# A change to a kernel

A Trainium2 kernel in raw Bass. Each change is traced through the code before it is run; then its result is given, and at the end why.

## The inputs

The reference program's inputs, by name, type and shape:

~~~text
dense_ctx: float32 [1024, 16]
ids: int32 [1024, 39]
tbl_0: float32 [12500, 16]
tbl_1: float32 [125000, 16]
tbl_2: float32 [1250, 16]
tbl_3: float32 [1250, 16]
tbl_4: float32 [125000, 16]
tbl_5: float32 [1250, 16]
tbl_6: float32 [1000, 16]
tbl_7: float32 [12500, 16]
tbl_8: float32 [12500, 16]
tbl_9: float32 [1000, 16]
tbl_10: float32 [1250, 16]
tbl_11: float32 [12500, 16]
tbl_12: float32 [1250, 16]
tbl_13: float32 [12500, 16]
tbl_14: float32 [125000, 16]
tbl_15: float32 [1250, 16]
tbl_16: float32 [12500, 16]
tbl_17: float32 [12500, 16]
tbl_18: float32 [1000, 16]
tbl_19: float32 [1000, 16]
tbl_20: float32 [1000, 16]
tbl_21: float32 [125000, 16]
tbl_22: float32 [1250, 16]
tbl_23: float32 [1000, 16]
tbl_24: float32 [12500, 16]
tbl_25: float32 [125000, 16]
tbl_26: float32 [1000, 16]
tbl_27: float32 [12500, 16]
tbl_28: float32 [125000, 16]
tbl_29: float32 [1250, 16]
tbl_30: float32 [1250, 16]
tbl_31: float32 [125000, 16]
tbl_32: float32 [1000, 16]
tbl_33: float32 [12500, 16]
tbl_34: float32 [125000, 16]
tbl_35: float32 [1250, 16]
tbl_36: float32 [1250, 16]
tbl_37: float32 [1000, 16]
tbl_38: float32 [1000, 16]
W_top1: float32 [272, 512]
b_top1: float32 [512]
W_top2: float32 [512, 256]
b_top2: float32 [256]
W_top3: float32 [256, 1]
L0_rec_w0: float32 [39, 39, 128]
L0_rec_w1: float32 [39, 64, 128]
L0_rec_w2: float32 [39, 64, 128]
L0_rec_b0: float32 [128]
L0_rec_b1: float32 [128]
L0_rec_b2: float32 [128]
~~~

## The kernel

This version passes the check below.

~~~python
from contextlib import ExitStack
import numpy as np
import concourse.bass as bass
from concourse import mybir
BATCH, FIELDS, DIM, DENSE = 1024, 39, 16, 16
SIZE = 128
HALF = SIZE // 2
HID1, HID2 = 512, 256
SAMPLES = 32
COLS = SAMPLES * DIM
TILES = BATCH // SAMPLES
DISTANCES = FIELDS // 2 + 1
BLOCKS = 3
SPREAD = -(-DISTANCES // BLOCKS)
OWN_ROWS = FIELDS + 1
PAIR_ROWS = BLOCKS * OWN_ROWS
L0_TAIL = (BLOCKS - 1) * OWN_ROWS
REPEATS = 3
SCRATCH_ROWS = OWN_ROWS + REPEATS * FIELDS
CHUNKS = 20
PAIRS = CHUNKS // 2
QUAD = 4
QUADS = CHUNKS // QUAD
GATHER = 128
GATHERS = OWN_ROWS * SAMPLES // GATHER
GATHERED_RING = 4
KINDS = {1: "PDPDPDPWWW", 2: "WPDPWPDPDP"}
LAG = 3
VECTOR_LAG = 2
ALL = [(la, j) for la in (1, 2) for j in range(PAIRS)]
KEPT = [(la, j) for la, j in ALL if KINDS[la][j] != "D"]
PASSING = [(la, j) for la, j in ALL if KINDS[la][j] == "D"]
SPLIT = [(la, j) for la, j in ALL if KINDS[la][j] != "W"]
KEPT_RING, PASSING_RING, HIGH_RING, LOW_RING = 4, 2, 4, 4
BATCHES = [(0, 8), (8, 16), (16, 24), (24, 31), (31, 32)]
BATCH_MAX = max(b - a for a, b in BATCHES) * SAMPLES
HALVES = HID1 // 256
def of_kind(la, kinds):
    return [j for j in range(PAIRS) if KINDS[la][j] in kinds]
def tensor_steps(la):
    out = []
    for j in range(PAIRS + LAG):
        if j < PAIRS:
            out.append(("first", j))
        if j >= LAG and KINDS[la][j - LAG] != "W":
            out.append(("low", j - LAG))
    return out
STEPS = {la: tensor_steps(la) for la in (1, 2)}
def slot(users, ring, k, what):
    return (len(users) * k + users.index(what)) % ring
def user_before(users, ring, k, what):
    tile, n = divmod(len(users) * k + users.index(what) - ring, len(users))
    return (tile, *users[n]) if tile >= 0 else None
def batch_of(k):
    return next(b for b, (first, end) in enumerate(BATCHES) if first <= k < end)
def build(nc, dense, ids, base, table, w0_fwd, w0_rev, w1_split, w1_whole, w2_split, w2_whole, w_top1, w_top2, columns, out):
    f32, f32r, i32 = mybir.dt.float32, mybir.dt.float32r, mybir.dt.int32
    ACT, ALU, AX = mybir.ActivationFunctionType, mybir.AluOpType, mybir.AxisListType
    with ExitStack() as ctx:
        def sb(name, shape, dt=f32):
            return ctx.enter_context(nc.sbuf_tensor(name, shape, dt))
        def ps(name, shape):
            return ctx.enter_context(nc.psum_tensor(name, shape, f32))
        def sem(name):
            return ctx.enter_context(nc.semaphore(name))
        n_split = {la: len(of_kind(la, "PD")) for la in (1, 2)}
        n_whole = {la: len(of_kind(la, "W")) for la in (1, 2)}
        index_sb = sb("index_sb", [GATHER, TILES * GATHERS], i32)
        base_sb = sb("base_sb", [GATHER, TILES * GATHERS], i32)
        w0_sb = sb("w0_sb", [PAIR_ROWS, SPREAD, SIZE])
        w_high = {la: sb(f"w{la}_high", [128, 2 * n_split[la], SIZE], f32r) for la in (1, 2)}
        w_low = {la: sb(f"w{la}_low", [128, 2 * n_split[la], SIZE], f32r) for la in (1, 2)}
        w_whole = {la: sb(f"w{la}_whole", [128, 2 * n_whole[la], SIZE]) for la in (1, 2)}
        columns_sb = sb("columns_sb", [128, 3 + HID1 // 128 + 2 * (HID2 // 128)])
        bias_sb = columns_sb[:, 0:3]
        bias_top1_sb = columns_sb[:, 3:3 + HID1 // 128]
        bias_top2_sb = columns_sb[:, 3 + HID1 // 128:3 + HID1 // 128 + HID2 // 128]
        top3_sb = columns_sb[:, 3 + HID1 // 128 + HID2 // 128:]
        top1_sb = sb("top1_sb", [128, 2, HID1])
        top1_dense_sb = sb("top1_dense_sb", [DENSE, HID1])
        top2_sb = sb("top2_sb", [128, HID1 // 128, HID2])
        dense_sb = sb("dense_sb", [DENSE, BATCH])
        left_sb = sb("left_sb", [128, 2, COLS])
        right_sb = sb("right_sb", [128, 2, SPREAD, COLS])
        gathered = sb("gathered", [GATHER, GATHERED_RING, GATHERS, DIM])
        x0_rows = sb("x0_rows", [128, CHUNKS, COLS])
        kept = sb("kept", [128, KEPT_RING, 2, COLS])
        high = sb("high", [128, HIGH_RING, 2, COLS], f32r)
        low = sb("low", [128, LOW_RING, 2, COLS], f32r)
        direct01 = sb("direct01", [128, 2, COLS])
        direct2 = sb("direct2", [128, COLS])
        features = sb("features", [128, 2, 2, BATCH_MAX])
        hidden1 = sb("hidden1", [128, HID1 // 128, BATCH_MAX])
        hidden2 = sb("hidden2", [128, HID2 // 128, BATCH_MAX])
        y_sb = sb("y_sb", [1, BATCH])
        z_ps = ps("z_ps", [128, 3, COLS])
        passing_ps = ps("passing_ps", [128, PASSING_RING, 2, COLS])
        spare_ps = ps("spare_ps", [128, 1, COLS])
        x0t = nc.dram_tensor("x0t", (TILES, SCRATCH_ROWS * SAMPLES, DIM), f32, kind="Internal").ap()
        s_ids = sem("ids_loaded")
        s_index = sem("index_ready")
        s_w0 = sem("w0_loaded")
        s_wsplit = sem("split_weights_loaded")
        s_wwhole = sem("whole_weights_loaded")
        s_columns = sem("columns_loaded")
        s_top = sem("top_weights_loaded")
        s_w0_ready = sem("w0_ready")
        s_w_high = sem("high_weights_ready")
        s_w_low = sem("low_weights_ready")
        s_gathered = [sem(f"rows_gathered{n}") for n in range(GATHERED_RING)]
        s_written = sem("rows_written_to_scratch")
        s_repeated = sem("rows_repeated")
        s_sides = [sem(f"sides_loaded{n}") for n in range(2)]
        s_x0 = [sem(f"x0_rows_spread{q}") for q in range(QUADS)]
        s_left = sem("left_in_psum")
        s_prod = {la: sem(f"products{la}_ready") for la in (0, 1, 2)}
        s_high = {la: sem(f"high{la}_ready") for la in (1, 2)}
        s_low_vector = {la: sem(f"low{la}_ready_from_vector") for la in (1, 2)}
        s_low_gpsimd = {la: sem(f"low{la}_ready_from_gpsimd") for la in (1, 2)}
        s_mm = {la: sem(f"contract_steps{la}") for la in (0, 1, 2)}
        s_z = {la: sem(f"z{la}_taken") for la in (0, 1, 2)}
        s_sum = sem("sums_ready")
        s_h1 = sem("hidden1_contracted")
        s_h1r = sem("hidden1_ready")
        s_h2 = sem("hidden2_contracted")
        s_h2r = sem("hidden2_ready")
        s_y = sem("y_contracted")
        s_yr = sem("y_ready")
        s_stored = sem("y_stored")
        def bank(role, k):
            return z_ps[:, (("xk", "sum", "other").index(role) + 2 * k) % 3, :]
        def step_done(k, la, kind, j):
            return len(STEPS[la]) * k + STEPS[la].index((kind, j)) + 1
        def high_done(k, la, j):
            return n_split[la] * k + of_kind(la, "PD").index(j) + 1
        def low_done(k, la, j):
            kind = KINDS[la][j]
            done = s_low_gpsimd if kind == "P" else s_low_vector
            return done[la], len(of_kind(la, kind)) * k + of_kind(la, kind).index(j) + 1
        def product_of(k, la, j):
            if KINDS[la][j] == "D":
                return passing_ps[:, slot(PASSING, PASSING_RING, k, (la, j)), :, :]
            return kept[:, slot(KEPT, KEPT_RING, k, (la, j)), :, :]
        def high_of(k, la, j):
            return high[:, slot(SPLIT, HIGH_RING, k, (la, j)), :, :]
        def low_of(k, la, j):
            return low[:, slot(SPLIT, LOW_RING, k, (la, j)), :, :]
        stage = kept[:, :, :, :].rearrange("p r n c -> p (r n c)")
        split_stage = {1: stage[:, 0:2 * n_split[1] * SIZE], 2: stage[:, 2 * n_split[1] * SIZE:2 * (n_split[1] + n_split[2]) * SIZE]}
        block = ctx.enter_context(nc.Block())
        @block.sync
        def _(sp):
            def rows_of(k, first, end):
                return x0t[k, first * SAMPLES:end * SAMPLES, :].rearrange("r d -> (r d)")
            def store(k):
                n = k % GATHERED_RING
                sp.wait_ge(s_gathered[n], 16 * GATHERS * (k // GATHERED_RING + 1))
                sp.dma_start(rows_of(k, 0, OWN_ROWS).rearrange("(p x) -> p x", p=GATHER),
                             gathered[:, n, :, :].rearrange("p g d -> p (g d)")).then_inc(s_written, 16)
            def repeat(k):
                sp.wait_ge(s_written, 16 * (k + 1))
                piece = FIELDS * COLS // 16
                after, once = rows_of(k, OWN_ROWS, SCRATCH_ROWS), rows_of(k, 1, OWN_ROWS)
                sp.dma_start(bass.AP(after.tensor, after.offset, [[piece, 16], [FIELDS * COLS, REPEATS], [1, piece]]),
                             bass.AP(once.tensor, once.offset, [[piece, 16], [0, REPEATS], [1, piece]])).then_inc(s_repeated, 16)
            def sides(k):
                sp.wait_ge(s_repeated, 16 * (k + 1))
                if k >= 2:
                    sp.wait_ge(s_mm[0], k - 1)
                for n in range(BLOCKS):
                    part = slice(OWN_ROWS * n, OWN_ROWS * (n + 1))
                    sp.dma_start(left_sb[part, k % 2, :], rows_of(k, 0, OWN_ROWS).rearrange("(h c) -> h c", c=COLS)).then_inc(s_sides[k % 2], 16)
                start = rows_of(k, 0, SCRATCH_ROWS)
                windows = bass.AP(start.tensor, start.offset, [[COLS, 128], [BLOCKS * COLS, SPREAD], [1, COLS]])
                sp.dma_start(right_sb[:, k % 2, :, :], windows).then_inc(s_sides[k % 2], 16)
            def spread(k, q):
                if k > 0:
                    sp.wait_ge(s_prod[2], PAIRS * (k - 1) + 2 * q + 2)
                for a in range(2):
                    h = 2 * QUAD * q + QUAD * a
                    sp.dma_start(x0_rows[HALF * a:HALF * (a + 1), QUAD * q:QUAD * (q + 1), :].rearrange("p c s -> p (c s)"),
                                 rows_of(k, h, h + QUAD).unsqueeze(0).broadcast_to([HALF, QUAD * COLS])).then_inc(s_x0[q], 16)
            sp.dma_start(index_sb[:, :], ids).then_inc(s_ids, 16)
            sp.dma_start(base_sb[:, :], base).then_inc(s_ids, 16)
            sp.dma_start(w0_sb[:, :, :].rearrange("p c s -> p (c s)"), w0_fwd).then_inc(s_w0, 16)
            rev = x0_rows[0:PAIR_ROWS, :, :].rearrange("p c s -> p (c s)")[:, 0:SPREAD * SIZE]
            sp.dma_start(rev, w0_rev).then_inc(s_w0, 16)
            sp.dma_start(columns_sb[:, :], columns).then_inc(s_columns, 16)
            sp.dma_start(split_stage[1], w1_split).then_inc(s_wsplit, 16)
            sp.dma_start(split_stage[2], w2_split).then_inc(s_wsplit, 16)
            sp.dma_start(w_whole[1][:, :, :].rearrange("p c s -> p (c s)"), w1_whole).then_inc(s_wwhole, 16)
            sp.dma_start(w_whole[2][:, :, :].rearrange("p c s -> p (c s)"), w2_whole).then_inc(s_wwhole, 16)
            store(0)
            repeat(0)
            sides(0)
            sp.wait_ge(s_w0_ready, 1)
            for q in range(QUADS):
                spread(0, q)
            store(1)
            repeat(1)
            sides(1)
            sp.dma_start(top1_sb[0:HALF, 0, :], w_top1[HALF:SIZE, :]).then_inc(s_top, 16)
            sp.dma_start(top1_sb[HALF:SIZE, 0, :], w_top1[0:HALF, :]).then_inc(s_top, 16)
            sp.dma_start(top1_sb[:, 1, :], w_top1[SIZE:2 * SIZE, :]).then_inc(s_top, 16)
            sp.dma_start(top1_dense_sb[:, :], w_top1[2 * SIZE:, :]).then_inc(s_top, 16)
            sp.dma_start(top2_sb[:, :, :], w_top2.rearrange("(m p) n -> p m n", p=128)).then_inc(s_top, 16)
            sp.dma_start(dense_sb[:, :], dense).then_inc(s_top, 16)
            store(2)
            repeat(2)
            for k in range(TILES):
                if k + 2 < TILES:
                    sides(k + 2)
                if k + 3 < TILES:
                    store(k + 3)
                    repeat(k + 3)
                if k + 1 < TILES:
                    for q in range(QUADS):
                        spread(k + 1, q)
            sp.wait_ge(s_yr, len(BATCHES))
            sp.dma_start(out.rearrange("b one -> one b"), y_sb[:, :]).then_inc(s_stored, 16)
            sp.wait_ge(s_stored, 16)
        @block.gpsimd
        def _(pool):
            def gather(k, g):
                if k >= TILES:
                    return
                n = k % GATHERED_RING
                at = GATHERS * k + g
                if g == 0 and k >= GATHERED_RING:
                    pool.wait_ge(s_written, 16 * (k - GATHERED_RING + 1))
                nc.gpsimd.indirect_dma_start(
                    out=gathered[:, n, g, :], out_offset=None, in_=table,
                    in_offset=bass.IndirectOffsetOnAxis(ap=index_sb[:, at:at + 1], axis=0),
                ).then_inc(s_gathered[n], 16)
            def subtract(k, la, j):
                pool.wait_ge(s_high[la], high_done(k, la, j))
                before = user_before(SPLIT, LOW_RING, k, (la, j))
                if before:
                    pool.wait_ge(s_mm[before[1]], step_done(before[0], before[1], "low", before[2]))
                nc.gpsimd.tensor_tensor(low_of(k, la, j), product_of(k, la, j), high_of(k, la, j).bitcast(f32),
                                        ALU.subtract).then_inc(s_low_gpsimd[la], 1)
            pool.wait_ge(s_index, 1)
            for k in range(4):
                for g in range(GATHERS):
                    gather(k, g)
            for k in range(TILES):
                g = 0
                for la in (1, 2):
                    for j in of_kind(la, "P"):
                        subtract(k, la, j)
                        gather(k + 4, g)
                        g += 1
                for g in range(g, GATHERS):
                    gather(k + 4, g)
        @block.tensor
        def _(pe):
            def contract0(k):
                if k >= TILES:
                    return
                pe.wait_ge(s_prod[0], 2 * (k + 1))
                if k >= 2:
                    pe.wait_ge(s_z[2], k - 1)
                z = bank("xk", k)
                for c in range(SPREAD):
                    rows = PAIR_ROWS if c < SPREAD - 1 else L0_TAIL
                    last = nc.tensor.matmul(z, w0_sb[0:rows, c, :], right_sb[0:rows, k % 2, c, :],
                                            start=(c == 0), stop=(c == SPREAD - 1))
                last.then_inc(s_mm[0], 1)
            def rows_in(j, n):
                return HALF if 2 * j + n == CHUNKS - 1 else 128
            def first(k, la, j):
                z = bank("sum", k)
                if j == 0:
                    if la == 1 and k > 0:
                        pe.wait_ge(s_prod[2], PAIRS * k)
                    if la == 2:
                        pe.wait_ge(s_z[1], 3 * (k + 1))
                ends = STEPS[la][-1] == ("first", j)
                if KINDS[la][j] == "W":
                    pe.wait_ge(s_prod[la], PAIRS * k + j + 1)
                    i = of_kind(la, "W").index(j)
                    for n in range(2):
                        p = rows_in(j, n)
                        last = nc.tensor.matmul(z, w_whole[la][0:p, 2 * i + n, :], product_of(k, la, j)[0:p, n, :],
                                                start=(j == 0 and n == 0), stop=(ends and n == 1))
                else:
                    pe.wait_ge(s_high[la], high_done(k, la, j))
                    i = of_kind(la, "PD").index(j)
                    for n in range(2):
                        p = rows_in(j, n)
                        moving = high_of(k, la, j)[0:p, n, :]
                        nc.tensor.matmul(z, w_high[la][0:p, 2 * i + n, :], moving, start=(j == 0 and n == 0), stop=False)
                        last = nc.tensor.matmul(z, w_low[la][0:p, 2 * i + n, :], moving, start=False, stop=False)
                last.then_inc(s_mm[la], 1)
            def second(k, la, j):
                if k < 0 or KINDS[la][j] == "W":
                    return
                z = bank("sum", k)
                ends = STEPS[la][-1] == ("low", j)
                pe.wait_ge(*low_done(k, la, j))
                i = of_kind(la, "PD").index(j)
                for n in range(2):
                    p = rows_in(j, n)
                    last = nc.tensor.matmul(z, w_high[la][0:p, 2 * i + n, :], low_of(k, la, j)[0:p, n, :],
                                            start=False, stop=(ends and n == 1))
                last.then_inc(s_mm[la], 1)
            def columns_of(b):
                return (BATCHES[b][1] - BATCHES[b][0]) * SAMPLES
            def mlp1(b, half):
                n = columns_of(b)
                if half == 0:
                    pe.wait_ge(s_sum, 2 * BATCHES[b][1])
                    pe.wait_ge(s_prod[0], 2 * min(BATCHES[b][1] + 3, TILES))
                    if b == 0:
                        pe.wait_ge(s_top, 6 * 16)
                else:
                    pe.wait_ge(s_h1r, 4 * b + 2)
                first_column = BATCHES[b][0] * SAMPLES
                for i in range(2):
                    cols = slice((2 * half + i) * 128, (2 * half + i + 1) * 128)
                    z = spare_ps[:, 0, 256 * i:256 * i + n]
                    nc.tensor.matmul(z, top1_sb[:, 0, cols], features[:, b % 2, 0, 0:n], start=True, stop=False)
                    nc.tensor.matmul(z, top1_sb[:, 1, cols], features[:, b % 2, 1, 0:n], start=False, stop=False)
                    last = nc.tensor.matmul(z, top1_dense_sb[:, cols], dense_sb[:, first_column:first_column + n], start=False, stop=True)
                last.then_inc(s_h1, 1)
            def mlp2(b):
                n = columns_of(b)
                pe.wait_ge(s_h1r, 4 * b + 4)
                for m in range(HID2 // 128):
                    for c in range(HID1 // 128):
                        last = nc.tensor.matmul(spare_ps[:, 0, 256 * m:256 * m + n], top2_sb[:, c, m * 128:(m + 1) * 128], hidden1[:, c, 0:n],
                                                start=(c == 0), stop=(c == HID1 // 128 - 1))
                last.then_inc(s_h2, 1)
            def mlp3(b):
                n = columns_of(b)
                pe.wait_ge(s_h2r, 2 * b + 2)
                for c in range(HID2 // 128):
                    last = nc.tensor.matmul(spare_ps[0:1, 0, 0:n], top3_sb[:, c:c + 1], hidden2[:, c, 0:n],
                                            start=(c == 0), stop=(c == HID2 // 128 - 1))
                last.then_inc(s_y, 1)
            def period(k):
                ended = [b for b, (_, end) in enumerate(BATCHES) if end == k]
                for j in range(PAIRS):
                    first(k, 1, j)
                    if j < LAG:
                        second(k - 1, 2, PAIRS - LAG + j)
                    else:
                        second(k, 1, j - LAG)
                for j in range(PAIRS - LAG, PAIRS):
                    second(k, 1, j)
                contract0(k + 1)
                for j in range(PAIRS):
                    first(k, 2, j)
                    if j >= LAG:
                        second(k, 2, j - LAG)
                    for b in ended:
                        if j == 2:
                            mlp1(b, 0)
                        if j == 4:
                            mlp1(b, 1)
                        if j == 6:
                            mlp2(b)
                        if j == 8:
                            mlp3(b)
            pe.wait_ge(s_w0_ready, 1)
            contract0(0)
            pe.wait_ge(s_w_low, 2)
            pe.wait_ge(s_wwhole, 2 * 16)
            for k in range(TILES):
                period(k)
            for j in range(PAIRS - LAG, PAIRS):
                second(TILES - 1, 2, j)
            b = len(BATCHES) - 1
            mlp1(b, 0)
            mlp1(b, 1)
            mlp2(b)
            mlp3(b)
        @block.vector
        def _(dve):
            def product(k, la, j):
                if la == 1 and j % 2 == 0:
                    dve.wait_ge(s_x0[j // 2], 2 * 16 * (k + 1))
                if j == 0:
                    dve.wait_ge(s_z[la - 1], 3 * k + 3 if la == 1 else 3 * k + 2)
                if KINDS[la][j] == "D":
                    before = user_before(PASSING, PASSING_RING, k, (la, j))
                    if before:
                        dve.wait_ge(*low_done(*before))
                else:
                    before = user_before(KEPT, KEPT_RING, k, (la, j))
                    if before and KINDS[before[1]][before[2]] == "W":
                        dve.wait_ge(s_mm[before[1]], step_done(before[0], before[1], "first", before[2]))
                    elif before:
                        dve.wait_ge(*low_done(*before))
                xk = bank("xk", k).unsqueeze(1).broadcast_to([128, 2, COLS])
                nc.vector.tensor_tensor(product_of(k, la, j), x0_rows[:, 2 * j:2 * j + 2, :], xk, ALU.mult).then_inc(s_prod[la], 1)
            def subtract(k, la, j):
                if KINDS[la][j] != "D":
                    return
                dve.wait_ge(s_high[la], high_done(k, la, j))
                before = user_before(SPLIT, LOW_RING, k, (la, j))
                if before:
                    dve.wait_ge(s_mm[before[1]], step_done(before[0], before[1], "low", before[2]))
                nc.vector.tensor_tensor(low_of(k, la, j), product_of(k, la, j), high_of(k, la, j).bitcast(f32),
                                        ALU.subtract).then_inc(s_low_vector[la], 1)
            def pair_products(k):
                if k >= TILES:
                    return
                dve.wait_ge(s_left, k + 1)
                for a, b in ((0, 4), (4, SPREAD)):
                    right = right_sb[0:PAIR_ROWS, k % 2, a:b, :]
                    nc.vector.tensor_tensor(right, right, spare_ps[0:PAIR_ROWS, :, :].broadcast_to([PAIR_ROWS, b - a, COLS]),
                                            ALU.mult).then_inc(s_prod[0], 1)
            def sums(k):
                b = batch_of(k)
                at = (k - BATCHES[b][0]) * SAMPLES
                dve.wait_ge(s_z[1], 3 * (k + 1))
                if b >= 2:
                    dve.wait_ge(s_h1, HALVES * (b - 1))
                nc.vector.tensor_reduce(features[:, b % 2, 0, at:at + SAMPLES], direct01[:, k % 2, :].rearrange("p (s d) -> p s d", d=DIM),
                                        AX.X, ALU.add).then_inc(s_sum, 1)
                dve.wait_ge(s_z[2], k + 1)
                nc.vector.tensor_reduce(features[:, b % 2, 1, at:at + SAMPLES], direct2[:, :].rearrange("p (s d) -> p s d", d=DIM),
                                        AX.X, ALU.add).then_inc(s_sum, 1)
            def layer(k, la):
                for j in range(PAIRS):
                    product(k, la, j)
                    if j >= VECTOR_LAG:
                        subtract(k, la, j - VECTOR_LAG)
                for j in range(PAIRS - VECTOR_LAG, PAIRS):
                    subtract(k, la, j)
            dve.wait_ge(s_ids, 2 * 16)
            nc.vector.tensor_tensor(index_sb[:, :], index_sb[:, :], base_sb[:, :], ALU.add).then_inc(s_index, 1)
            dve.wait_ge(s_w0, 2 * 16)
            rev = x0_rows[0:PAIR_ROWS, :, :].rearrange("p c s -> p (c s)")[:, 0:SPREAD * SIZE]
            w0 = w0_sb[:, :, :].rearrange("p c s -> p (c s)")
            nc.vector.tensor_tensor(w0, w0, rev, ALU.add).then_inc(s_w0_ready, 1)
            for la in (1, 2):
                dve.wait_ge(s_w_high, la)
                nc.vector.tensor_tensor(w_low[la][:, :, :].rearrange("p c s -> p (c s)"), split_stage[la],
                                        w_high[la][:, :, :].rearrange("p c s -> p (c s)").bitcast(f32), ALU.subtract).then_inc(s_w_low, 1)
            pair_products(0)
            pair_products(1)
            dve.wait_ge(s_w_low, 2)
            for k in range(TILES):
                layer(k, 1)
                pair_products(k + 2)
                if k > 0:
                    sums(k - 1)
                layer(k, 2)
            sums(TILES - 1)
        @block.scalar
        def _(act):
            def take_left(k):
                if k >= TILES:
                    return
                act.wait_ge(s_sides[k % 2], (BLOCKS + 1) * 16 * (k // 2 + 1))
                if k > 0:
                    act.wait_ge(s_prod[0], 2 * k)
                nc.scalar.activation(spare_ps[0:PAIR_ROWS, 0, :], left_sb[0:PAIR_ROWS, k % 2, :], ACT.Copy).then_inc(s_left, 1)
            def round_high(k, la, j):
                if KINDS[la][j] == "W":
                    return
                act.wait_ge(s_prod[la], PAIRS * k + j + 1)
                before = user_before(SPLIT, HIGH_RING, k, (la, j))
                if before:
                    act.wait_ge(s_mm[before[1]], step_done(before[0], before[1], "first", before[2]))
                    act.wait_ge(*low_done(*before))
                nc.scalar.activation(high_of(k, la, j), product_of(k, la, j), ACT.Copy).then_inc(s_high[la], 1)
            def relu(dst, src, bias, done):
                nc.scalar.activation(dst, src, ACT.Relu, bias=bias).then_inc(done, 1)
            def take_z0(k):
                if k >= TILES:
                    return
                act.wait_ge(s_mm[0], k + 1)
                if k >= 2:
                    act.wait_ge(s_sum, 2 * (k - 2) + 1)
                z, bias = bank("xk", k), bias_sb[:, 0:1]
                relu(direct01[HALF:SIZE, k % 2, :], z[HALF:SIZE, :], bias[HALF:SIZE, :], s_z[0])
                act.wait_ge(s_z[0], 3 * k + 1)
                relu(z[HALF:SIZE, :], z[0:HALF, :], bias[0:HALF, :], s_z[0])
                act.wait_ge(s_z[0], 3 * k + 2)
                relu(z[0:HALF, :], z[0:HALF, :], bias[0:HALF, :], s_z[0])
            def take_z1(k):
                act.wait_ge(s_mm[1], len(STEPS[1]) * (k + 1))
                z, xk, bias = bank("sum", k), bank("xk", k), bias_sb[:, 1:2]
                relu(xk[0:HALF, :], z[0:HALF, :], bias[0:HALF, :], s_z[1])
                relu(xk[HALF:SIZE, :], z[0:HALF, :], bias[0:HALF, :], s_z[1])
                relu(direct01[0:HALF, k % 2, :], z[HALF:SIZE, :], bias[HALF:SIZE, :], s_z[1])
            def take_z2(k):
                if k < 0:
                    return
                act.wait_ge(s_mm[2], len(STEPS[2]) * (k + 1))
                if k > 0:
                    act.wait_ge(s_sum, 2 * k)
                relu(direct2[:, :], bank("sum", k), bias_sb[:, 2:3], s_z[2])
            def columns_of(b):
                return (BATCHES[b][1] - BATCHES[b][0]) * SAMPLES
            def mlp_relu1(b, half):
                n = columns_of(b)
                act.wait_ge(s_h1, HALVES * b + half + 1)
                for i in range(2):
                    m = 2 * half + i
                    relu(hidden1[:, m, 0:n], spare_ps[:, 0, 256 * i:256 * i + n], bias_top1_sb[:, m:m + 1], s_h1r)
            def mlp_relu2(b):
                n = columns_of(b)
                act.wait_ge(s_h2, b + 1)
                for m in range(HID2 // 128):
                    relu(hidden2[:, m, 0:n], spare_ps[:, 0, 256 * m:256 * m + n], bias_top2_sb[:, m:m + 1], s_h2r)
            def mlp_out(b):
                n = columns_of(b)
                first_column = BATCHES[b][0] * SAMPLES
                act.wait_ge(s_y, b + 1)
                nc.scalar.activation(y_sb[:, first_column:first_column + n], spare_ps[0:1, 0, 0:n], ACT.Copy).then_inc(s_yr, 1)
            def period(k):
                ended = [b for b, (_, end) in enumerate(BATCHES) if end == k]
                for j in range(PAIRS):
                    round_high(k, 1, j)
                    if j == 4:
                        take_z2(k - 1)
                take_left(k + 2)
                take_z1(k)
                for j in range(PAIRS):
                    round_high(k, 2, j)
                    if j == 3:
                        for b in ended:
                            mlp_relu1(b, 0)
                        take_z0(k + 1)
                    for b in ended:
                        if j == 5:
                            mlp_relu1(b, 1)
                        if j == 7:
                            mlp_relu2(b)
                        if j == 9:
                            mlp_out(b)
            act.wait_ge(s_wsplit, 2 * 16)
            for la in (1, 2):
                nc.scalar.activation(w_high[la][:, :, :].rearrange("p c s -> p (c s)"), split_stage[la], ACT.Copy).then_inc(s_w_high, 1)
            take_left(0)
            take_left(1)
            act.wait_ge(s_columns, 16)
            take_z0(0)
            for k in range(TILES):
                period(k)
            take_z2(TILES - 1)
            b = len(BATCHES) - 1
            mlp_relu1(b, 0)
            mlp_relu1(b, 1)
            mlp_relu2(b)
            mlp_out(b)
def chunks_of(w, la):
    full = np.concatenate([w, np.zeros((2 * CHUNKS - FIELDS, HALF, SIZE), w.dtype)])
    full = full.reshape(QUADS, 2, QUAD, HALF, SIZE).transpose(1, 3, 0, 2, 4).reshape(128, PAIRS, 2 * SIZE)
    return [full[:, of_kind(la, kinds), :].reshape(128, -1) for kinds in ("PD", "W")]
def kernel(**inputs):
    import concourse.bacc as bacc
    from concourse.bass_utils import run_bass_kernel_spmd
    a = {name: np.ascontiguousarray(x) for name, x in inputs.items()}
    tables = [a[f"tbl_{f}"] for f in range(FIELDS)]
    starts = np.cumsum([0] + [len(t) for t in tables[:-1]]).astype(a["ids"].dtype)
    def by_gather(x):
        rows = x.reshape(TILES, SAMPLES, FIELDS).transpose(0, 2, 1)
        rows = np.concatenate([rows, rows[:, :OWN_ROWS - FIELDS]], axis=1)
        return rows.reshape(TILES, GATHER, GATHERS).transpose(1, 0, 2).reshape(GATHER, -1)
    h = np.arange(FIELDS)[:, None]
    j = np.arange(BLOCKS * SPREAD)[None, :]
    w0 = a["L0_rec_w0"]
    def by_distance(w, distances):
        full = np.zeros((OWN_ROWS, *w.shape[1:]), w.dtype)
        full[:FIELDS] = np.where(distances[:, :, None], w, full[:FIELDS])
        return full.reshape(OWN_ROWS, SPREAD, BLOCKS, SIZE).transpose(2, 0, 1, 3).reshape(PAIR_ROWS, SPREAD * SIZE)
    other = (h + j) % FIELDS
    w1_split, w1_whole = chunks_of(a["L0_rec_w1"], 1)
    w2_split, w2_whole = chunks_of(a["L0_rec_w2"], 2)
    arrays = {
        "dense": a["dense_ctx"].T,
        "ids": by_gather(a["ids"]),
        "base": by_gather(np.broadcast_to(starts, a["ids"].shape)),
        "table": np.concatenate(tables),
        "w0_fwd": by_distance(w0[h, other], np.broadcast_to(j < DISTANCES, other.shape)),
        "w0_rev": by_distance(w0[other, h], np.broadcast_to((j > 0) & (j < DISTANCES), other.shape)),
        "w1_split": w1_split, "w1_whole": w1_whole, "w2_split": w2_split, "w2_whole": w2_whole,
        "w_top1": a["W_top1"], "w_top2": a["W_top2"],
        "columns": np.concatenate([a[n].reshape(-1, 128) for n in ("L0_rec_b0", "L0_rec_b1", "L0_rec_b2", "b_top1", "b_top2", "W_top3")]).T,
    }
    arrays = {f"in_{name}": np.ascontiguousarray(x) for name, x in arrays.items()}
    nc = bacc.Bacc("TRN2", target_bir_lowering=False, num_devices=1)
    ap = {name[3:]: nc.dram_tensor(name, x.shape, mybir.dt.from_np(x.dtype), kind="ExternalInput").ap()
          for name, x in arrays.items()}
    out = nc.dram_tensor("out_y", (BATCH, 1), mybir.dt.float32, kind="ExternalOutput").ap()
    build(nc, out=out, **ap)
    r = run_bass_kernel_spmd(nc, [arrays], core_ids=[0])
    return r.results[0]["out_y"]
~~~

## The check

Each version is built for the chip and then run in the instruction-level simulator with its race detector on. The run must end, and the outputs must be finite and agree with the reference within bounds. A version can fail by a data race, a semaphore race, a deadlock, NaN or inf, wrong values, a read of memory that it has not written, or a refusal by the build. The simulator fills memory that was never written with NaN and refuses most reads of bytes that still belong to an earlier tile.

## Change 1, to the kernel above

~~~diff
--- before.py
+++ after.py
@@ -16,6 +16,7 @@
 PAIR_ROWS = BLOCKS * OWN_ROWS
 L0_TAIL = (BLOCKS - 1) * OWN_ROWS
 REPEATS = 3
+COPIES = 16
 SCRATCH_ROWS = OWN_ROWS + REPEATS * FIELDS
 CHUNKS = 20
 PAIRS = CHUNKS // 2
@@ -97,6 +98,7 @@
         passing_ps = ps("passing_ps", [128, PASSING_RING, 2, COLS])
         spare_ps = ps("spare_ps", [128, 1, COLS])
         x0t = nc.dram_tensor("x0t", (TILES, SCRATCH_ROWS * SAMPLES, DIM), f32, kind="Internal").ap()
+        x0c = nc.dram_tensor("x0c", (TILES, COPIES, QUADS, QUAD * COLS), f32, kind="Internal").ap()
         s_ids = sem("ids_loaded")
         s_index = sem("index_ready")
         s_w0 = sem("w0_loaded")
@@ -110,6 +112,7 @@
         s_gathered = [sem(f"rows_gathered{n}") for n in range(GATHERED_RING)]
         s_written = sem("rows_written_to_scratch")
         s_repeated = sem("rows_repeated")
+        s_copied = [sem(f"row_copies_written{n}") for n in range(2)]
         s_sides = [sem(f"sides_loaded{n}") for n in range(2)]
         s_x0 = [sem(f"x0_rows_spread{q}") for q in range(QUADS)]
         s_left = sem("left_in_psum")
@@ -163,6 +166,11 @@
                 after, once = rows_of(k, OWN_ROWS, SCRATCH_ROWS), rows_of(k, 1, OWN_ROWS)
                 sp.dma_start(bass.AP(after.tensor, after.offset, [[piece, 16], [FIELDS * COLS, REPEATS], [1, piece]]),
                              bass.AP(once.tensor, once.offset, [[piece, 16], [0, REPEATS], [1, piece]])).then_inc(s_repeated, 16)
+            def copy(k):
+                for a in range(2):
+                    start = rows_of(k, QUAD * a, SCRATCH_ROWS)
+                    quads = bass.AP(start.tensor, start.offset, [[0, COPIES // 2], [2 * QUAD * COLS, QUADS], [1, QUAD * COLS]])
+                    sp.dma_start(x0c[k, COPIES // 2 * a:COPIES // 2 * (a + 1), :, :], quads).then_inc(s_copied[k % 2], 16)
             def sides(k):
                 sp.wait_ge(s_repeated, 16 * (k + 1))
                 if k >= 2:
@@ -176,10 +184,11 @@
             def spread(k, q):
                 if k > 0:
                     sp.wait_ge(s_prod[2], PAIRS * (k - 1) + 2 * q + 2)
-                for a in range(2):
-                    h = 2 * QUAD * q + QUAD * a
-                    sp.dma_start(x0_rows[HALF * a:HALF * (a + 1), QUAD * q:QUAD * (q + 1), :].rearrange("p c s -> p (c s)"),
-                                 rows_of(k, h, h + QUAD).unsqueeze(0).broadcast_to([HALF, QUAD * COLS])).then_inc(s_x0[q], 16)
+                if q == 0:
+                    sp.wait_ge(s_copied[k % 2], 2 * 16 * (k // 2 + 1))
+                copies = x0c[k, :, q, :].unsqueeze(1)
+                sp.dma_start(x0_rows[:, QUAD * q:QUAD * (q + 1), :].rearrange("p c s -> p (c s)"),
+                             copies.broadcast_to([COPIES, 128 // COPIES, QUAD * COLS])).then_inc(s_x0[q], 16)
             sp.dma_start(index_sb[:, :], ids).then_inc(s_ids, 16)
             sp.dma_start(base_sb[:, :], base).then_inc(s_ids, 16)
             sp.dma_start(w0_sb[:, :, :].rearrange("p c s -> p (c s)"), w0_fwd).then_inc(s_w0, 16)
@@ -192,12 +201,14 @@
             sp.dma_start(w_whole[2][:, :, :].rearrange("p c s -> p (c s)"), w2_whole).then_inc(s_wwhole, 16)
             store(0)
             repeat(0)
+            copy(0)
             sides(0)
             sp.wait_ge(s_w0_ready, 1)
             for q in range(QUADS):
                 spread(0, q)
             store(1)
             repeat(1)
+            copy(1)
             sides(1)
             sp.dma_start(top1_sb[0:HALF, 0, :], w_top1[HALF:SIZE, :]).then_inc(s_top, 16)
             sp.dma_start(top1_sb[HALF:SIZE, 0, :], w_top1[0:HALF, :]).then_inc(s_top, 16)
@@ -207,12 +218,14 @@
             sp.dma_start(dense_sb[:, :], dense).then_inc(s_top, 16)
             store(2)
             repeat(2)
+            copy(2)
             for k in range(TILES):
                 if k + 2 < TILES:
                     sides(k + 2)
                 if k + 3 < TILES:
                     store(k + 3)
                     repeat(k + 3)
+                    copy(k + 3)
                 if k + 1 < TILES:
                     for q in range(QUADS):
                         spread(k + 1, q)
@@ -379,7 +392,7 @@
         def _(dve):
             def product(k, la, j):
                 if la == 1 and j % 2 == 0:
-                    dve.wait_ge(s_x0[j // 2], 2 * 16 * (k + 1))
+                    dve.wait_ge(s_x0[j // 2], 16 * (k + 1))
                 if j == 0:
                     dve.wait_ge(s_z[la - 1], 3 * k + 3 if la == 1 else 3 * k + 2)
                 if KINDS[la][j] == "D":
~~~

### Trace

1. The hunks in order.
- `COPIES = 16` is a new constant.
- `x0c` is a new Internal DRAM tensor, (32, 16, 5, 2048) f32.
- `s_copied` adds two semaphores, chosen by `k % 2`.
- `copy(k)` is two DMAs on the sync queue that read `x0t[k]`, write `x0c[k]` and increment `s_copied[k % 2]`.
- `spread(k, q)` becomes one DMA of 128 partitions from `x0c` in place of two from `x0t`, with a wait on `s_copied` at `q == 0`.
- `copy(0)`, `copy(1)`, `copy(2)` and, in the loop, `copy(k + 3)` each follow the matching `repeat`.
- The vector engine's wait in `product` becomes `16 * (k + 1)`.

2. Source of the copy. `start = rows_of(k, QUAD * a, SCRATCH_ROWS)` begins at row 4a, each row being COLS = 512 elements. The pattern is `[[0, 8], [4096, 5], [1, 2048]]`. For a=0 it reads rows 0-3, 8-11, 16-19, 24-27, 32-35; for a=1 rows 4-7 up to 36-39. The highest row is 39, inside OWN_ROWS = 40, so only bytes of `store(k)` are read. `repeat(k)` comes just before and has `sp.wait_ge(s_written, 16 * (k + 1))`. Only one store is outstanding at that wait, because the next store is issued after it. The full increment means the store has landed. The concurrent `repeat(k)` writes rows 40 and up, so it does not overlap these reads. The source is sound.

3. Destination and values. `x0c[k, 8a:8a+8, :, :]` is (8, 5, 2048), the same shape as the source, and each k has its own region, so no older data is overwritten. In `spread`, `x0c[k, :, q, :].unsqueeze(1)` is (16, 1, 2048), broadcast to (16, 8, 2048). Walked in order, partition p takes copy p // 8. Partitions 0-63 take copies 0-7 (rows 8q to 8q+3), and 64-127 take copies 8-15 (rows 8q+4 to 8q+7). That equals the old `h = 2 * QUAD * q + QUAD * a`. Values are right once the copies have landed.

4. Is the new spread operand legal? The destination is (128, 2048) and the source (16, 8, 2048): equally many elements, different ranks. The SBUF side takes its partitions from dim 0 and no later dim steps a partition. Whether the builder accepts unequal ranks is not shown by the printed lines, and the Trainium skill does not say. Descriptor counts are far below the limit on the sync queue. This leaves a small uncertainty.

5. The count on `s_x0`. One DMA per spread adds 16 instead of 32, and the wait is `16 * (k + 1)`. At k=0 it is 16, at k=31 it is 512 after 32 spreads. Are increments of different k mixed? `spread(k, q)` waits `s_prod[2]` at `PAIRS * (k - 1) + 2 * q + 2`; those products come after the layer-1 products that waited for the previous spread. So one spread per q is outstanding. The same wait also covers the last read of chunks 4q to 4q+3, pairs 2q and 2q+1. For k=0, `s_w0_ready` covers the reverse weights staged in `x0_rows`. Closed.

6. The wait on `s_copied`, first trips. Sync order at the start: `copy(0)` raises semaphore 0 by 32 in all; `spread(0, 0)` waits `2 * 16 * (0 // 2 + 1)` = 32. Only `copy(0)` is outstanding there, so this wait is clean. Later spreads of the same k follow that wait in sync program order. Then come `copy(1)` on semaphore 1 and `copy(2)` on semaphore 0.

7. Loop trip k=0: `sides(2)`, `store(3)`, `repeat(3)`, `copy(3)`, then `spread(1, 0)`. `copy(3)` raises `s_copied[1]`, as `copy(1)` does. The wait of `spread(1, 0)` is `s_copied[1]` at 32, and it is issued after `copy(3)`. Has anything already proved that `copy(1)` is complete? The waits between are `s_repeated` in `sides(1)`, `s_gathered` and `s_written` for tiles 2 and 3, and `s_repeated` and `s_mm[0]` in `sides(2)`. None is raised by `copy(1)` or by work that consumes `x0c[1]`. So no wait has counted any of the four DMAs now issued on that semaphore, 64 possible increments, against a wait for 32.

8. Does being on one queue settle it? The Trainium skill's DMA page states that completion is not FIFO per issuing engine and that two in-flight DMAs sharing a semaphore can pass a wait before the earlier one lands. With the slowest dimension 8 on both sides, each copy would use at most 8 engines. On that page's account the sequencer then posts the other 8 increments at once. Four such copies give 4 × 8 = 32 increments that stand for no data, exactly the awaited value. Queue order therefore does not close the suspicion.

9. Other trips. At trip k=1, `copy(4)` is issued before `spread(2, 0)` waits `s_copied[0]` at 64; `copy(2)` has not been waited on either. At k=10, `copy(13)` precedes the wait of `spread(11, 0)` for 192, with 224 issued. At k=28, `copy(31)` precedes the wait for 480, with 512 issued. At k=29 and k=30 no further copies exist, and the waits of 512 equal the totals. The lead of copy over spread is two tiles, so parity selects the same semaphore on almost every trip.

10. Other waits. The awaited totals are always reached, and `copy` adds no wait, so no deadlock arises. `s_sides` keeps its gate `sp.wait_ge(s_mm[0], k - 1)`, and `s_repeated` still has one outstanding DMA per wait. The removed spread reads of `x0t` leave no dangling count.

11. Weighing. The decisive fault is `s_copied[k % 2]` being shared by `copy(k + 1)` and `copy(k + 3)` while no earlier wait has counted either at the wait of `spread(k + 1, 0)`. It exists from loop trip 0 on every schedule, as a wait that increments of another copy can meet. A refusal over the ranks in step 4 is possible but unsupported. The forecast is a semaphore race on `s_copied`.

Verdict before the run: it fails with a semaphore race (chance of passing: 6 in 100).

### Result

The version failed with a semaphore race.

~~~text
SemaphoreRace: SP (I-116) waits for semaphore $117 row_copies_written1 >= 32, which can be met by SP (I-83) (incremented it to 16), SP (I-84) (incremented it to 32) and also by SP (I-112) (incremented it to 48), SP (I-113) (incremented it to 64): on hardware the wait may pass after either.
~~~

## Trying a fix

Step 7 found this: I-116, `spread(1, 0)`, awaits 32 on `row_copies_written1`; I-83 and I-84 are `copy(1)`, I-112 and I-113 `copy(3)`. Three tiles' copies can be issued but not yet counted at such a wait, so a repair needs three semaphores in rotation, with matching counts.

~~~diff
--- before.py
+++ after.py
@@ -113,5 +113,5 @@
         s_written = sem("rows_written_to_scratch")
         s_repeated = sem("rows_repeated")
-        s_copied = [sem(f"row_copies_written{n}") for n in range(2)]
+        s_copied = [sem(f"row_copies_written{n}") for n in range(3)]
         s_sides = [sem(f"sides_loaded{n}") for n in range(2)]
         s_x0 = [sem(f"x0_rows_spread{q}") for q in range(QUADS)]
@@ -171,5 +171,5 @@
                     start = rows_of(k, QUAD * a, SCRATCH_ROWS)
                     quads = bass.AP(start.tensor, start.offset, [[0, COPIES // 2], [2 * QUAD * COLS, QUADS], [1, QUAD * COLS]])
-                    sp.dma_start(x0c[k, COPIES // 2 * a:COPIES // 2 * (a + 1), :, :], quads).then_inc(s_copied[k % 2], 16)
+                    sp.dma_start(x0c[k, COPIES // 2 * a:COPIES // 2 * (a + 1), :, :], quads).then_inc(s_copied[k % 3], 16)
             def sides(k):
                 sp.wait_ge(s_repeated, 16 * (k + 1))
@@ -186,5 +186,5 @@
                     sp.wait_ge(s_prod[2], PAIRS * (k - 1) + 2 * q + 2)
                 if q == 0:
-                    sp.wait_ge(s_copied[k % 2], 2 * 16 * (k // 2 + 1))
+                    sp.wait_ge(s_copied[k % 3], 2 * 16 * (k // 3 + 1))
                 copies = x0c[k, :, q, :].unsqueeze(1)
                 sp.dma_start(x0_rows[:, QUAD * q:QUAD * (q + 1), :].rearrange("p c s -> p (c s)"),
~~~

At the wait of `spread(k + 1, 0)` only copies k + 1, k + 2 and k + 3 can be issued but not yet counted, now on three different semaphores. `copy(k + 4)`, the next on the awaited one, is issued after that wait. Tile 31 awaits 352 on semaphore 1, the sum of its eleven copies. One more semaphore is a small cost; a fault hidden behind the first in the new reads or in `s_x0` is the remaining risk, and looks unlikely. Chance of passing: 91 in 100.

The patched version passed the check.

The run confirms the rotation of three semaphores, and the patch cures the fault: every wait on `s_copied` now equals the full total issued before it on its semaphore. The patched version was not run on a chip. The change and its issue order are kept, at the cost of one semaphore. "a repair needs three semaphores" is too strong: with two, `copy(k + 3)` moved below the spread loop would also do, by the code, giving up part of its lead.

## Why change 1 failed

The rule is the Trainium skill's on DMA: completion is not FIFO per issuing engine, and two DMAs in flight on one semaphore can pass a wait before the earlier one lands. Before the change, `spread` read `x0t` directly, and the `s_written` wait in `repeat`, earlier in SP's order, had proved those rows stored.

The message shows the race on the count; no chip run was made to see whether `spread` reads unwritten rows of `x0c`.

The trace in hindsight. The forecast was right, and step 7 decided it. The totals of step 9 recount correctly: 192 against 224, 480 against 512, then 512 against 512.

Step 7's list, "The waits between are `s_repeated` in `sides(1)`, `s_gathered` and `s_written` for tiles 2 and 3, and `s_repeated` and `s_mm[0]` in `sides(2)`", is incomplete. `spread(1, 0)` also waits first for `s_prod[2]` at 2. Those are tile 0 products, fed by `x0c[0]`; none of them waits on `row_copies_written1`.

Step 4 left open whether unequal ranks build. The patched version keeps that operand and passes, so the build accepts it.

To carry over. When DMAs are issued ahead of their waits, list before each wait every DMA already issued on its semaphore. The awaited value must equal their full total, unless the DMAs that it leaves out are ordered after those that it counts.
